# A change to a kernel

A Trainium2 kernel in raw Bass. Each change is traced through the code before it is run; then its result is given, and at the end why.

## The inputs

The reference program's inputs, by name, type and shape:

~~~text
x: float32 [16, 128, 256]
ctx_1024: float32 [16, 128, 256]
mask_1x1xSxS2_if1: int32 [1, 1, 128, 128]
mask_BxSxS2_fk0: float32 [16, 128, 128]
g_xattn: float32 [2]
g_ffn: float32 [2]
L0_xattn_Wq: float32 [256, 256]
L0_xattn_bq: float32 [256]
L0_xattn_Wk: float32 [256, 256]
L0_xattn_bk: float32 [256]
L0_xattn_Wv: float32 [256, 256]
L0_xattn_bv: float32 [256]
L0_xattn_Wo: float32 [256, 256]
L0_xattn_bo: float32 [256]
L0_ffn_Wg: float32 [8, 256, 256]
L0_ffn_Wu: float32 [8, 256, 256]
L0_ffn_Wd: float32 [8, 256, 256]
L0_ffn_Wr: float32 [256, 8]
L0_ffn_temperature: float32 [1]
L1_xattn_Wq: float32 [256, 256]
L1_xattn_bq: float32 [256]
L1_xattn_Wk: float32 [256, 256]
L1_xattn_bk: float32 [256]
L1_xattn_Wv: float32 [256, 256]
L1_xattn_bv: float32 [256]
L1_ffn_wg: float32 [256, 8]
L1_ffn_w1: float32 [8, 256, 1024]
L1_ffn_w2: float32 [8, 1024, 256]
~~~

## The kernel

This version passes the check below. Parts that the changes do not touch are left out, as marked.

~~~python
import math
from contextlib import ExitStack
import numpy as np
import concourse.bass as bass
from concourse import mybir
ALU = mybir.AluOpType
ACT = mybir.ActivationFunctionType
AX = mybir.AxisListType
F32 = mybir.dt.float32
F32R = mybir.dt.float32r
BF16 = mybir.dt.bfloat16
I32 = mybir.dt.int32
P = 128
B, S, D = 16, 128, 256
K2 = D // P
H, DH = 16, 16
T = B * S
GB = 4
G = B // GB
GT = GB * S
UNITS = 2 * B
E = 8
I0 = 256
NF = G * E
GU, W2C = 4 * I0, 6 * I0
HT = 2 * S
NH = B // 2
STEPS = B + 5
# ... lines 29 to 41 left out
C_ID, C_TRI, C_ODD, C_IDX, C_REV, C_TOK, C_OWN = 0, 128, 256, 257, 257 + 128, 257 + 256, 257 + 260
# ... lines 43 to 73 left out
def block_kernel(nc, x, ctxT, maskf, mask0, gx, gf, wa0, bcols, bv0, bo0, w0, wrs, temp, wa1, bv1,
                 w1, w2, const, out, slots):
    with ExitStack() as ctx:
# ... lines 77 to 81 left out
        ps = psum
        MX, ST, TL, GA, UP, DN = 0, 2, 4, 5, 6, 7
        x_all = sb("x_all", B * ROW).rearrange("p (t c) -> p t c", c=ROW)
        cst = sb("cst", C_N)
        ident = cst[:, C_ID:C_ID + P]
# ... lines 87 to 121 left out
        xH = [[w[:, i * K2 * HT:(i + 1) * K2 * HT].rearrange("p (k t) -> p k t", k=K2) for w in xnT_both] for i in range(2)]
# ... lines 123 to 145 left out
        lgT = fcut(GT)
# ... lines 147 to 159 left out
        xn0 = [fcut(D) for _ in range(2)]
# ... lines 161 to 191 left out
        tok_idx = sb("tok_idx", B, I32)
# ... lines 193 to 221 left out
        c_hi, c_lo = sem("ctx_high"), sem("ctx_low")
        ln0, xt_tr, xt_hi, xt_lo = sem("xn_ready"), sem("xn_transposed"), sem("xnT_high"), sem("xnT_low")
        pj_k, pj_v, pj_q = sem("k_projected"), sem("v_projected"), sem("q_projected")
        k_hi, k_lo, k_m = sem("k_high"), sem("k_low"), sem("k_masked")
        v_ok = sem("v_ready")
        q_hi, q_lo, q_mh, q_m = sem("q_high"), sem("q_low"), sem("q_high_masked"), sem("q_low_masked")
# ... lines 228 to 231 left out
        ln1, x1t, x1_hi, x1_lo = sem("xn1_ready"), sem("xn1_transposed"), sem("xn1T_high"), sem("xn1T_low")
# ... lines 233 to 237 left out
        hh, hl, dn, ac = sem("h_high"), sem("h_low"), sem("down_ready"), sem("x_accumulated")
        lg, lgc, lgt = sem("logits_ready"), sem("logits_copied"), sem("logits_transposed")
# ... lines 240 to 285 left out
        def slot_cols(t):
            return t.rearrange("p k (b t) -> p b k t", b=2)
        def in_bank(i):
            return ps[:, i, :].rearrange("p (b k t) -> p b k t", b=2, k=K2)
# ... lines 290 to 295 left out
        def runs(n):
            return 0 <= n < NF
        @block.sync
        def _(sp):
# ... lines 300 to 329 left out
            x_load(2, 4, B)
# ... lines 331 to 333 left out
            for b in range(STEPS):
                for n in experts_of(b):
                    if runs(n) and n + 2 < NF:
# ... lines 337 to 340 left out
                if b % 2 and h + 2 < NH:
                    sp.wait_ge(c_lo, h + 1)
                    ctx0_load(h + 2)
            sp.wait_ge(pv, B)
# ... lines 345 to 365 left out
            sp.wait_ge(c_lo, NH)
# ... lines 367 to 369 left out
            with sp.Fori(0, G - 1) as g:
# ... lines 371 to 373 left out
            sp.wait_ge(c3_lo.sem, c3_lo.total(G))
            sp.wait_ge(s1m.sem, s1m.total(G))
            load4(0, slice(0, 1))
            base_out(G - 1)
            sp.wait_ge(s_disp, 16 * B + 16)
            sp.wait_ge(s_base, 16 * G)
            sp.wait_ge(dsb.sem, dsb.total(G))
            for n, tiles in enumerate((slice(0, 4), slice(4, B))):
                sp.dma_start(xs[:, tiles, :], slots[tiles.start * P:tiles.stop * P, :].rearrange("(t p) c -> p t c", p=P)
                             ).then_inc(s_xs[n], 16)
                if n == 0:
                    load4(1, slice(1, 2))
            with sp.Fori(0, E // 2 - 1) as g:
                for i in range(2):
                    sp.wait_ge(w4_hi.sem, w4_hi.now(g, 2 * i + 2))
                    alone(sp)
                    sp.wait_ge(w4_l1.sem, w4_l1.now(g, i + 1))
                    alone(sp)
                    sp.wait_ge(w4_l2.sem, w4_l2.now(g, i + 1))
                    alone(sp)
                    load4(i, bass.ds(2 * g + 2 + i, 1))
        @block.scalar
        def _(act):
            for s in (c3_hi,):
                s.credit(act)
            def ctx_high(h):
                act.wait_ge(s_c[h % 2], 16 * (h // 2) + 16)
                if h >= 2:
# ... lines 402 to 412 stand in the diff
                    if h >= 2:
                        act.wait_ge(k_m, 2 * (h - 2) + m + 1)
                        act.wait_ge(sc_k, 4 * (h - 1))
                    act.activation(kT[h % 2][0][:, m, :], halves(bank)[:, m, :], ACT.Identity, bias=biasc[:, 2 + m:3 + m]
                                   ).then_inc(k_hi, 1)
            def q_high(h, bank):
                act.wait_ge(pj_q, 2 * h + 2)
                for m in range(2):
                    if h >= 2:
                        act.wait_ge(sc_q, 4 * (h - 1))
                    act.activation(qT[h % 2][:, m, :], halves(bank)[:, m, :], ACT.Identity, bias=biasc[:, m:m + 1]
                                   ).then_inc(q_hi, 1)
                for m in range(2):
                    act.wait_ge(q_hi, 2 * h + m + 1)
                    if h >= 2:
                        act.wait_ge(sc_k, 4 * (h - 1))
                    for r in range(2):
                        act.activation(qM[h % 2][0][:, m, r, :], qT[h % 2][:, m, :], ACT.Copy, scale=parity[:, r:r + 1]
                                       ).then_inc(q_mh, 1)
# ... lines 432 to 437 left out
            def o_copy(b):
# ... lines 439 to 441 left out
                act.activation(oT_raw, ps[:, TL, :].rearrange("p (c q) -> p c q", c=4), ACT.Copy).then_inc(o_raw, 1)
            def o_high(b):
# ... lines 444 to 446 left out
                act.activation(oT[0], front(TL), ACT.Copy).then_inc(oT_hi, 1)
            def x1_high(b):
                act.wait_ge(x1t, b + 1)
                act.activation(xnF[b // GB % 2][0][:, :, b % GB * P:(b % GB + 1) * P], front(TL), ACT.Copy).then_inc(x1_hi, 1)
            def silu(n, m):
# ... lines 452 to 455 left out
                act.activation(gu[i % 2], ps[:, GA, :], ACT.Silu).then_inc(sl, 1)
            def h_high(n, m):
# ... lines 458 to 461 left out
                act.activation(hT[n % 2][0][:, m, :], gu[i % 2], ACT.Copy).then_inc(hh, 1)
            def routing_exps(g):
                act.wait_ge(r_z, g + 1)
                act.activation(rt[2], rt[1], ACT.Exp, scale=-1.0).then_inc(r_inh, 1)
                act.wait_ge(r_dist, g + 1)
                act.activation(rt[4], rt[3], ACT.Exp, scale=-1.0 / 0.1).then_inc(r_in, 1)
                act.activation(rt[5], rt[3], ACT.Exp, scale=-1.0 / 0.3).then_inc(r_out, 1)
            def ctx3_high(g):
                act.wait_ge(s_c3, g * 16 + 16)
                act.wait_ge(pv3.sem, pv3.before(g, 2))
                act.activation(cT[0], c_in, ACT.Copy).then_inc(c3_hi.sem, 1)
            ctx_high(0)
            def weights_high(n):
                m = ORDER0[n]
                act.wait_ge(s_waraw[m], 16)
                act.activation(wa[0][:, m, :, :], wa0_raw[:, m, :, :], ACT.Copy).then_inc(s_wa_hi, 1)
            for n in range(3):
# ... lines 479 to 537 stand in the diff
            def split(g, i, a):
                act.wait_ge(s_raw4[i], 32 * g + 32)
                if not isinstance(g, int) or (g, i) != (0, 0):
                    act.wait_ge(d4.sem, d4.before(g, i + 1))
                act.activation(w4[i][0][:, a, :], raw4[i][:, a, :], ACT.Copy).then_inc(w4_hi.sem, 1)
            def turn3(ga, gb, gn):
                if gb is not None:
                    act.wait_ge(t1.sem, t1.now(gb, 1))
                    act.wait_ge(a1.sem, a1.before(gb, 2))
                    act.activation(p1T, ps[:, 4, :].rearrange("p (b q) -> p b q", b=GB), ACT.Copy).then_inc(p1_ok.sem, 1)
                    if ga is None:
                        act.wait_ge(a1.sem, a1.total(G))
                        split(0, 0, 0)
                if ga is not None:
                    for c in range(2):
                        act.wait_ge(nat.sem, nat.now(ga, 2 * c + 2))
                        act.wait_ge(pq3.sem, pq3.before(ga, 2))
                        act.activation(two_seqs(xnT[0], c), in_bank(2 + c), ACT.Copy).then_inc(na_hi.sem, 1)
# ... lines 556 to 563 left out
                if gb is not None:
                    for c in range(2):
                        act.wait_ge(nbt.sem, nbt.now(gb, 2 * c + 2))
                        act.wait_ge(l1.sem, l1.before(gb, 1))
                        act.activation(two_seqs(xnT_b[0], c), in_bank(6 + c), ACT.Copy).then_inc(nb_hi.sem, 1)
                if gn is not None:
                    ctx3_high(gn)
                if gb is not None:
                    act.wait_ge(l1.sem, l1.now(gb, 1))
                    act.wait_ge(l1t.sem, l1t.before(gb, 1))
                    act.activation(lg1T[0:E, :], ps[0:E, 5, :], ACT.Copy).then_inc(l1c.sem, 1)
# ... lines 575 to 584 left out
            with act.Fori(0, G - 2) as g:
                turn3(g + 1, g, g + 2)
            turn3(G - 1, G - 2, None)
            turn3(None, G - 1, None)
            for s in (di_hi, h1_hi):
                s.credit(act)
            def slots_high(g, i):
                act.wait_ge(xd_t.sem, xd_t.now(g, i + 1))
                act.wait_ge(h1.sem, h1.before(g, 8 * i + 8))
                act.activation(slot_cols(diT[i][0]), in_bank(6 + i), ACT.Copy).then_inc(di_hi.sem, 1)
# ... lines 595 to 599 left out
            def turn(g, last):
                for i in range(2):
                    nxt = (g, 1) if i == 0 else (g + 1, 0)
                    more = i == 0 or not last
                    for f in range(8):
                        hidden(g, i, f)
                        if more and f == 1:
                            split(*nxt, 0)
                    if more:
                        slots_high(*nxt)
                        split(*nxt, 1)
# ... lines 611 to 616 left out
        def _(dve):
# ... lines 618 to 622 left out
            def weights_low(n):
                m = ORDER0[n]
                dve.wait_ge(s_wa_hi, n + 1)
                dve.tensor_tensor(wa[1][:, m, :, :], wa0_raw[:, m, :, :], wa[0][:, m, :, :], ALU.subtract).then_inc(s_wa_lo, 1)
            def constants_ready():
                dve.wait_ge(s_const, 16)
                su.done(dve.tensor_scalar(neg_ident[:, :], ident, -1.0, None, ALU.mult))
# ... lines 630 to 632 left out
                su.done(dve.tensor_scalar(ones_r[:, :], ident, 0.0, 1.0, ALU.mult, ALU.add))
                su.done(dve.tensor_copy(tri_b[:, :], cst[:, C_TRI:C_TRI + P]))
                su.done(dve.tensor_copy(ident_b[:, :], ident))
# ... lines 636 to 641 left out
            def small_ready():
# ... lines 643 to 655 left out
                su.done(dve.tensor_tensor(wr[1][:, :, :, 0:E], wr_raw, wr[0][:, :, :, 0:E], ALU.subtract))
                dve.tensor_scalar(bo0r, bo0r, tgate[:, 0:1], None, ALU.mult).then_inc(s_bo, 1)
                dve.wait_ge(su.sem, su.last)
            def x_of(g, b):
                if isinstance(g, int):
                    return x_all[:, g * GB + b, 0:D]
                return x_all[:, bass.ds(g * GB + b, 1), 0:D].rearrange("p a d -> p (a d)")
            def normalise(b, n, dst, done):
                dve.tensor_scalar(dst, x_all[:, b, 0:D], mv[:, n, 0:1], rstd[:, n:n + 1], ALU.subtract, ALU.mult
                                  ).then_inc(done, 1)
            def norm0(h):
                dve.wait_ge(s_x[min(h, 2)], 16)
                for i in range(2):
                    vs.done(dve.bn_stats(stats[:, i, :], x_all[:, 2 * h + i, 0:D]))
                dve.wait_ge(vs.sem, vs.last)
                for i in range(2):
                    vs.done(dve.bn_aggr(mv[:, i, :], stats[:, i, :]))
                dve.wait_ge(vs.sem, vs.last)
                reciprocal_root(dve, step, mv[:, 0:2, 1:2].rearrange("p n o -> p (n o)"), rstd[:, 0:2], newton[:, 0:2])
                if h:
# ... lines 676 to 684 stand in the diff
                    dve.scalar_tensor_tensor(kT[h % 2][1][:, m, :], halves(bank)[:, m, :], biasc[:, 2 + m:3 + m],
                                             kT[h % 2][0][:, m, :], ALU.add, ALU.subtract).then_inc(k_lo, 1)
            def v_add(h, bank):
                dve.wait_ge(pj_v, h + 1)
                dve.tensor_tensor(v0[h % 2][:, :, :, 0:DH], ps[:, bank, :].rearrange("p (b h d) -> p b h d", b=2, d=DH),
                                  bv0r.rearrange("p (o h d) -> p o h d", o=1, d=DH).to_broadcast([P, 2, H, DH]), ALU.add
                                  ).then_inc(v_ok, 1)
            def q_low(h, bank):
                dve.wait_ge(q_hi, 2 * h + 2)
                for m in range(2):
                    if h:
                        dve.wait_ge(q_m, 4 * (h - 1) + 2 * m + 2)
                    dve.scalar_tensor_tensor(qL[:, m, :], halves(bank)[:, m, :], biasc[:, m:m + 1], qT[h % 2][:, m, :],
                                             ALU.add, ALU.subtract).then_inc(q_lo, 1)
                for m in range(2):
                    dve.wait_ge(q_lo, 2 * h + m + 1)
                    for r in range(2):
                        dve.tensor_scalar(qM[h % 2][1][:, m, r, :], qL[:, m, :], parity[:, r:r + 1], None, ALU.mult
                                          ).then_inc(q_m, 1)
            def maximum(u):
# ... lines 705 to 707 left out
                dve.tensor_reduce(mx[u % 2], ps[:, MX:MX + 2, :].rearrange("p j (h k) -> p (j h) k", k=P), AX.X, ALU.max
                                  ).then_inc(mx_ok, 1)
            def o_normalise(b):
                o_ps = ps[:, TL, :].rearrange("p (h d) -> p h d", d=32)
# ... lines 712 to 718 left out
            def o_low(b):
                dve.wait_ge(oT_hi, b + 1)
                dve.tensor_tensor(oT[1], front(TL), oT[0], ALU.subtract).then_inc(oT_lo, 1)
            def residual(b):
# ... lines 723 to 725 left out
                dve.scalar_tensor_tensor(xo, ps[:, TL, 256:512], tgate[:, 0:1], xo, ALU.mult, ALU.add).then_inc(x1, 1)
# ... lines 727 to 739 left out
            def x1_low(b):
                dve.wait_ge(x1_hi, b + 1)
                sel = slice(b % GB * P, (b % GB + 1) * P)
                dve.tensor_tensor(xnF[b // GB % 2][1][:, :, sel], front(TL), xnF[b // GB % 2][0][:, :, sel], ALU.subtract
                                  ).then_inc(x1_lo, 1)
            def h_mult(n, m):
# ... lines 746 to 748 left out
                dve.tensor_tensor(gu[i % 2], gu[i % 2], ps[:, UP, :], ALU.mult).then_inc(hm, 1)
            def h_low(n, m):
                i = 2 * n + m
                dve.wait_ge(hh, i + 1)
                dve.tensor_tensor(hT[n % 2][1][:, m, :], gu[i % 2], hT[n % 2][0][:, m, :], ALU.subtract).then_inc(hl, 1)
# ... lines 754 to 785 left out
            def routing_z(g):
                dve.wait_ge(lgt, g + 1)
                if g:
                    dve.wait_ge(s_wexp, g)
                dve.tensor_scalar(rt[1], ps[:, MX + 1, 0:GB * E], scal[:, 5:6], -80.0, ALU.mult, ALU.max).then_inc(r_z, 1)
# ... lines 791 to 816 left out
            def x_norm3(g):
                dsa.last = 0
                if isinstance(g, int):
                    dve.wait_ge(ac, 2 * E)
                    dve.wait_ge(x1t, B)
# ... lines 822 to 831 left out
                for b in range(GB):
                    alone(dve)
                    steps.done(dve.bn_aggr(mv3[:, half * GB + b, :], st3[:, half * GB + b, :]))
                dve.wait_ge(steps.sem, steps.now(g, steps.last))
            def root3(steps, g, half):
                sel = slice(half * GB, (half + 1) * GB)
                reciprocal_root(dve, lambda ins: dve.wait_ge(steps.sem, steps.now(g, steps.done(ins))),
                                mv3[:, sel, 1:2].rearrange("p n o -> p (n o)"), rstd3[:, sel], newton3[:, sel])
            def normalise3(g, b, half, xn3, turned, sig):
                n = half * GB + b
                if b == 0:
                    dve.wait_ge(turned.sem, turned.before(g, GB))
                dve.tensor_scalar(xn3[b], x_of(g, b), mv3[:, n, 0:1], rstd3[:, n:n + 1], ALU.subtract, ALU.mult
                                  ).then_inc(sig.sem, 1)
            weights_low(0)
            norm0(0)
            constants_ready()
            weights_low(1)
# ... lines 850 to 856 stand in the diff
            dve.wait_ge(su.sem, su.last)
# ... lines 858 to 878 stand in the diff
                if 1 <= b <= B:
                    residual(b - 1)
                if runs(fa - 1):
                    accumulate(fa - 1, 1)
                if runs(fa):
# ... lines 884 to 893 stand in the diff
                    h_mult(fb, 0)
                if runs(fb - 1):
# ... lines 896 to 918 stand in the diff
                s.credit(dve)
            dve.wait_ge(ac, 2 * NF)
            def turn3(ga, gb, gn):
                dsb.last = 0
                def seqb(ins):
                    dve.wait_ge(dsb.sem, dsb.now(gb, dsb.done(ins)))
                if gb is not None:
                    dve.wait_ge(e1.sem, e1.now(gb, GB))
                    seqb(dve.reciprocal(gsc, sum1))
                    seqb(dve.tensor_scalar(gsc, gsc, tgate[:, 1:2], None, ALU.mult))
                if ga is not None:
                    for c in range(2):
                        dve.wait_ge(na_hi.sem, na_hi.now(ga, c + 1))
                        dve.tensor_tensor(two_seqs(xnT[1], c), in_bank(2 + c), two_seqs(xnT[0], c), ALU.subtract
                                          ).then_inc(na_lo.sem, 1)
                if gb is not None:
                    for b in range(GB):
# ... lines 936 to 950 left out
                if gb is not None:
# ... lines 952 to 955 left out
                    for c in range(2):
                        dve.wait_ge(nb_hi.sem, nb_hi.now(gb, c + 1))
                        dve.tensor_tensor(two_seqs(xnT_b[1], c), in_bank(6 + c), two_seqs(xnT_b[0], c), ALU.subtract
# ... lines 959 to 974 left out
                def pick_expert():
# ... lines 976 to 981 left out
                    dve.tensor_tensor(r3[2], lp, over8(top), ALU.subtract).then_inc(ex1.sem, 1)
# ... lines 983 to 1012 left out
            with dve.Fori(0, G - 2) as g:
                turn3(g + 1, g, g + 2)
            turn3(G - 1, G - 2, None)
            turn3(None, G - 1, None)
# ... lines 1017 to 1025 left out
            def slots_low(g, i):
                dve.wait_ge(di_hi.sem, di_hi.now(g, i + 1))
                dve.tensor_tensor(slot_cols(diT[i][1]), in_bank(6 + i), slot_cols(diT[i][0]), ALU.subtract
                                  ).then_inc(di_lo.sem, 1)
            def split_w2(g, i):
                dve.wait_ge(w4_hi.sem, w4_hi.now(g, 2 * i + 2))
                dve.tensor_tensor(w4[i][1][:, 1, :], raw4[i][:, 1, :], w4[i][0][:, 1, :], ALU.subtract).then_inc(w4_l2.sem, 1)
            def hidden_low(g, i, f):
                dve.wait_ge(h1_hi.sem, h1_hi.now(g, 8 * i + f + 1))
                dve.scalar_tensor_tensor(h4[i][1][:, f, :], ps[:, f % 4, 0:CAP], 0.0, h4[i][0][:, f, :], ALU.max, ALU.subtract
# ... lines 1036 to 1047 left out
            def turn(g, last):
                for i in range(2):
                    nxt = (g, 1) if i == 0 else (g + 1, 0)
                    more = i == 0 or not last
                    if more:
                        if i == 1:
                            dve.wait_ge(s_xs[1], 16)
                        slots_norm(*nxt)
                    for f in range(8):
                        hidden_low(g, i, f)
                    if more:
                        slots_low(*nxt)
                        split_w2(*nxt)
# ... lines 1061 to 1069 left out
        def _(pe):
            for s in (nat, pv3):
                s.credit(pe)
            THREE = ((0, 0), (0, 1), (1, 0))
            def product(dst, left, right, last_of=None):
                n = 0
                for k in range(K2):
                    for i, j in THREE:
                        mm = pe.matmul(dst, left(i, k), right(j, k), start=(n == 0), stop=(n == 3 * K2 - 1))
                        n += 1
                return mm
            def k_project(h, bank):
                pe.wait_ge(c_hi, h + 1)
                pe.wait_ge(c_lo, h + 1)
                for m in range(2):
                    product(ps[:, bank, m * HT:(m + 1) * HT], lambda i, k: wa[i][:, 1, k, m * P:(m + 1) * P],
                            lambda j, k: cH[h % 2][j][:, k, :]).then_inc(pj_k, 1)
            def v_project(h, bank):
                pe.wait_ge(c_lo, h + 1)
                for s in range(2):
# ... lines 1090 to 1100 stand in the diff
                for m in range(2):
                    product(ps[:, bank, m * HT:(m + 1) * HT], lambda i, k: wa[i][:, 0, k, m * P:(m + 1) * P],
                            lambda j, k: xH[h % 2][j][:, k, :]).then_inc(pj_q, 1)
            def hide_for_max(u):
                if u:
                    pe.wait_ge(mx_ok, u)
                if u % 8 == 3 and u > 8:
                    pe.wait_ge(r_z, u // 8)
                for j in range(2):
                    pe.matmul(ps[:, MX + j, :], ident_b[:, :], hide[:, 0:1, :].to_broadcast([P, 4, P]), start=True, stop=False,
                              skip_group_check=True)
            def hide_shifted(u):
                if u:
                    pe.wait_ge(ex, u)
                for j in range(2):
                    pe.matmul(ps[:, ST + j, :], ident_b[:, :], hide[:, 1:2, :].to_broadcast([P, 4, P]), start=True, stop=False,
                              skip_group_check=True)
            def scores_for_max(u):
# ... lines 1119 to 1123 left out
                for m in range(2):
                    for j in range(2):
                        r = 32 * (2 * gp + j)
                        mm = pe.matmul(ps[:, MX + j, m * 256:(m + 1) * 256], qT[h % 2][r:r + 32, m, t:t + P],
                                       kM[h % 2][r:r + 32, m, :, t:t + P], start=False, stop=True, skip_group_check=True)
                mm.then_inc(sc_q, 1)
            def scores_shifted(u):
                b, gp = u // 2, u % 2
                h, t = b // 2, b % 2 * P
                if u % 4 == 0:
                    pe.wait_ge(k_lo, 2 * h + 2)
# ... lines 1135 to 1138 left out
                        for j in range(2):
                            r = 32 * (2 * gp + j)
                            pe.matmul(ps[:, ST + j, m * 256:(m + 1) * 256], kT[h % 2][i][r:r + 32, m, t:t + P],
                                      qM[h % 2][jj][r:r + 32, m, :, t:t + P], start=False, stop=False, skip_group_check=True)
            def shift(u):
                pe.wait_ge(dg, u + 1)
                for j in range(2):
                    mm = pe.matmul(ps[:, ST + j, :], ones_r[:, :], diag[:, 4 * j:4 * j + 4, :],
                                   start=False, stop=True, skip_group_check=True)
                mm.then_inc(sc_k, 1)
            def scores(u):
                if u + 1 < UNITS:
                    hide_for_max(u + 1)
                hide_shifted(u)
                if u + 1 < UNITS:
                    scores_for_max(u + 1)
                scores_shifted(u)
                shift(u)
# ... lines 1157 to 1166 stand in the diff
                        c = 2 * gp + j
                        for s in range(4):
                            head = (s // 2) * 8 + c * 2 + s % 2
                            mm = pe.matmul(ps[32 * s:32 * s + 32, TL, c * P:(c + 1) * P], v0[h % 2][:, b % 2, head, :],
                                           probs[gp][:, 4 * j + s, :], start=True, stop=True, skip_group_check=True)
                mm.then_inc(pv, 1)
            def o_transpose(b):
                pe.wait_ge(o_raw, b + 1)
                for c in range(4):
                    mm = pe.transpose(ps[:, TL, c * P:(c + 1) * P], oT_raw[:, c, :], ident)
                mm.then_inc(o_tr, 1)
            def o_back(b):
                pe.wait_ge(o_n, b + 1)
                for k in range(K2):
                    mm = pe.transpose(ps[:, TL, k * P:(k + 1) * P], o_tok[:, k * P:(k + 1) * P], ident)
                mm.then_inc(o_nt, 1)
            def out_project(b):
                pe.wait_ge(oT_lo, b + 1)
                product(ps[:, TL, 256:512], lambda i, k: oT[i][:, k, :], lambda j, k: wa[j][:, 3, k, :]).then_inc(wo, 1)
            def x1_transpose(b):
                pe.wait_ge(ln1, b + 1)
                for k in range(K2):
                    mm = pe.transpose(ps[:, TL, k * P:(k + 1) * P], xn1[:, k * P:(k + 1) * P], ident)
                mm.then_inc(x1t, 1)
            def gate_up(n, m):
                g, i = n // E, 2 * n + m
                if m == 0:
                    pe.wait_ge(gu_lo, n + 1)
                    if n % E == 0:
                        pe.wait_ge(x1_lo, GB * g + GB)
                if i:
                    pe.wait_ge(sl, i)
                product(ps[:, GA, :], lambda a, k: w2s[n % 2][a][:, k * I0 + m * P:k * I0 + (m + 1) * P],
# ... lines 1200 to 1202 left out
                product(ps[:, UP, :], lambda a, k: w2s[n % 2][a][:, 2 * I0 + k * I0 + m * P:2 * I0 + k * I0 + (m + 1) * P],
                        lambda c, k: xnF[g % 2][c][:, k, :]).then_inc(up, 1)
            def down(n, half):
                if half == 0:
                    pe.wait_ge(d_lo, n + 1)
                    pe.wait_ge(hl, 2 * n + 2)
                if 2 * n + half:
                    pe.wait_ge(ac, 2 * n + half)
                for j in range(2):
                    t = 2 * half + j
                    mm = product(ps[:, DN, j * D:(j + 1) * D], lambda a, k: hT[n % 2][a][:, k, t * P:(t + 1) * P],
                                 lambda c, k: w2s[n % 2][c][:, GU + k * D:GU + (k + 1) * D])
                mm.then_inc(dn, 1)
            def logits0(g):
                pe.wait_ge(mx_ok, min(UNITS, 2 * GB * (g + 1) + 3))
                product(ps[:, MX, :], lambda i, k: wr[i][:, 0, k, :], lambda j, k: xnF[g % 2][j][:, k, :]).then_inc(lg, 1)
            def logits0_transpose(g):
                pe.wait_ge(lgc, g + 1)
                for t in range(GB):
                    mm = pe.transpose(ps[:, MX + 1, t * E:(t + 1) * E], lgT[0:E, t * P:(t + 1) * P], ident[0:E, 0:E])
                mm.then_inc(lgt, 1)
# ... lines 1224 to 1248 stand in the diff
                    o_back(b - 1)
                if runs(fa - 1):
                    down(fa - 1, 0)
                if runs(fa):
                    gate_up(fa, 1)
                if 1 <= b <= B:
                    out_project(b - 1)
                if runs(fa - 1):
                    down(fa - 1, 1)
                if b < B:
# ... lines 1259 to 1292 stand in the diff
                s.credit(pe)
            pe.wait_ge(sl, 2 * NF)
            pe.wait_ge(hm, 2 * NF)
            pe.wait_ge(x1_lo, B)
            pe.wait_ge(r_z, G)
            pe.wait_ge(s_wa1_lo, 1)
            def turn3(ga, gb):
                def transposes3(g, b, xn3, bank, sig, done):
                    pe.wait_ge(sig.sem, sig.now(g, b + 1))
                    for k in range(K2):
                        mm = pe.transpose(ps[:, bank + b // 2, (b % 2) * 256 + k * P:(b % 2) * 256 + (k + 1) * P],
                                          xn3[b][:, k * P:(k + 1) * P], ident)
                    mm.then_inc(done.sem, 1)
                if gb is not None:
                    for b in range(GB):
                        pe.wait_ge(e1.sem, e1.now(gb, b + 1))
                        mm = pe.transpose(ps[:, 4, b * P:(b + 1) * P], sc1[:, b, :], ident)
                    mm.then_inc(t1.sem, 1)
# ... lines 1311 to 1323 left out
                if gb is not None:
# ... lines 1325 to 1328 left out
                    for b in range(GB):
                        mm = pe.matmul(ps[:, 6 + b // 2, (b % 2) * D:(b % 2 + 1) * D], p1T[:, b, :], v1[:, b, :], start=True, stop=True)
                        if b % 2:
                            mm.then_inc(a1.sem, 1)
                if ga is not None:
# ... lines 1334 to 1337 left out
                    for c in range(2):
                        for i in range(2):
                            b = 2 * c + i
                            mm = product(ps[:, 2 + c, i * D:(i + 1) * D], lambda i, k: cT[i][:, k, b * P:(b + 1) * P],
                                         lambda j, k: wa[j][:, 2, k, :])
                        mm.then_inc(pv3.sem, 1)
# ... lines 1344 to 1350 left out
                if ga is not None:
# ... lines 1352 to 1356 left out
                    for b in range(GB):
                        for k in range(2):
                            mm = pe.matmul(ps[:, 4, b * P:(b + 1) * P], q1[:, k, b * P:(b + 1) * P], k1[:, k, b * P:(b + 1) * P],
                                           start=(k == 0), stop=(k == 1))
                    mm.then_inc(s1.sem, 1)
# ... lines 1362 to 1366 left out
                if gb is not None:
                    pe.wait_ge(l1c.sem, l1c.now(gb, 1))
                    alone(pe)
                    for b in range(GB):
                        mm = pe.transpose(ps[:, 5, b * E:(b + 1) * E], lg1T[0:E, b * P:(b + 1) * P], ident[0:E, 0:E])
                    mm.then_inc(l1t.sem, 1)
# ... lines 1373 to 1382 left out
            with pe.Fori(0, G - 1) as g:
                turn3(g + 1, g)
            turn3(None, G - 1)
            for s in (xd_t, h1, d4):
                s.credit(pe)
            def slots_transposed(g, i):
                pe.wait_ge(xd_ok.sem, xd_ok.now(g, 2 * i + 2))
                pe.wait_ge(di_lo.sem, di_lo.before(g, i + 1))
                for j in range(2):
                    for k in range(K2):
                        mm = pe.transpose(ps[:, 6 + i, j * 256 + k * P:j * 256 + (k + 1) * P], xd[j][:, k * P:(k + 1) * P], ident)
                mm.then_inc(xd_t.sem, 1)
# ... lines 1395 to 1404 left out
            def down4(g, i):
# ... lines 1406 to 1408 left out
                for j in range(2):
                    for f in range(8):
                        if j == 0:
                            pe.wait_ge(h1_lo.sem, h1_lo.now(g, 8 * i + f + 1))
                        for n, (a, b) in enumerate(THREE):
                            mm = pe.matmul(ps[:, 4 + i, j * D:(j + 1) * D], h4[i][a][:, f, j * P:(j + 1) * P],
                                           w4[i][b][:, 1, f * D:(f + 1) * D], start=(f == 0 and n == 0), stop=(f == 7 and n == 2))
                mm.then_inc(d4.sem, 1)
# ... lines 1417 to 1428 left out
        def _(pool):
            for s in (c3_lo, w4_l1, out_left):
                s.credit(pool)
            def ctx0_low(h):
                pool.wait_ge(c_hi, h + 1)
                pool.tensor_tensor(cH[h % 2][1], c_half[h % 2], cH[h % 2][0], ALU.subtract).then_inc(c_lo, 1)
# ... lines 1435 to 1449 left out
            def gate_up_split(n):
# ... lines 1451 to 1456 left out
                pool.tensor_tensor(w2s[i][1][:, 0:GU], raw[i][:, 0:GU], w2s[i][0][:, 0:GU], ALU.subtract).then_inc(gu_lo, 1)
            def down_split(n):
# ... lines 1459 to 1463 left out
                pool.tensor_tensor(w2s[i][1][:, GU:W2C], raw[i][:, GU:W2C], w2s[i][0][:, GU:W2C], ALU.subtract
# ... lines 1465 to 1479 left out
            for b in range(STEPS):
                fa, fb = experts_of(b)
                nxt = (b + 1) // 2 + 1
                if b < B:
                    diagonals(2 * b + 1)
                if runs(fa):
                    down_split(fa)
                if b % 2 and nxt < NH:
                    ctx0_low(nxt)
                if runs(fb) and fb:
                    gate_up_split(fb)
                if b < B:
                    x_with_bias(b)
                if b + 1 < B:
                    diagonals(2 * b + 2)
                if runs(fb) and fb:
                    down_split(fb)
                if b % 2 and nxt < NH:
                    k_masks(nxt)
# ... lines 1499 to 1501 left out
                elif runs(fb + 1):
                    gate_up_split(fb + 1)
            pool.wait_ge(s_wa1, 16)
            pool.wait_ge(wo, B)
            pool.tensor_copy(wa[0][:, 0:3, :, :], wa1_raw).then_inc(s_wa1_hi, 1)
            pool.wait_ge(s_wa1_hi, 1)
            pool.tensor_tensor(wa[1][:, 0:3, :, :], wa1_raw, wa[0][:, 0:3, :, :], ALU.subtract).then_inc(s_wa1_lo, 1)
            def split_w1(g, i):
                pool.wait_ge(w4_hi.sem, w4_hi.now(g, 2 * i + 1))
                pool.tensor_tensor(w4[i][1][:, 0, :], raw4[i][:, 0, :], w4[i][0][:, 0, :], ALU.subtract).then_inc(w4_l1.sem, 1)
            def ctx_low(g):
                pool.wait_ge(c3_hi.sem, c3_hi.now(g, 1))
                pool.tensor_tensor(cT[1], c_in, cT[0], ALU.subtract).then_inc(c3_lo.sem, 1)
# ... lines 1515 to 1521 left out
            for g in range(1, G):
# ... lines 1523 to 1525 left out
            dispatch(G - 2)
            split_w1(0, 0)
            dispatch(G - 1)
# ... lines 1529 to 1572 left out
def kernel(**inputs):
# ... lines 1574 to 1581 left out
    out = nc.dram_tensor("out", (B, S, D), F32, kind="ExternalOutput").ap()
# ... lines 1583 to 1586 left out
~~~

## The check

Each version is built for the chip and then run in the instruction-level simulator with its race detector on. The run must end, and the outputs must be finite and agree with the reference within bounds. A version can fail by a data race, a semaphore race, a deadlock, NaN or inf, wrong values, a read of memory that it has not written, or a refusal by the build. The simulator fills memory that was never written with NaN and refuses most reads of bytes that still belong to an earlier tile.

## Change 1, to the kernel above

~~~diff
--- before.py
+++ after.py
@@ -402,11 +402,11 @@
                     act.wait_ge(pj_k, 2 * (h - 2) + 2)
                     act.wait_ge(pj_v, h - 1)
                 act.activation(cH[h % 2][0], c_half[h % 2], ACT.Copy).then_inc(c_hi, 1)
-            def xn_high(h):
+            def xn_high(h, bank):
                 act.wait_ge(xt_tr, h + 1)
                 if h >= 2:
                     act.wait_ge(pj_q, 2 * (h - 2) + 2)
-                act.activation(slot_cols(xH[h % 2][0]), in_bank(TL), ACT.Copy).then_inc(xt_hi, 1)
+                act.activation(slot_cols(xH[h % 2][0]), in_bank(bank), ACT.Copy).then_inc(xt_hi, 1)
             def k_high(h, bank):
                 act.wait_ge(pj_k, 2 * h + 2)
                 for m in range(2):
@@ -479,59 +479,69 @@
                 weights_high(n)
             act.wait_ge(s_small, 16 * 8)
             k_high(0, GA)
-            xn_high(0)
+            xn_high(0, TL)
             weights_high(3)
             act.wait_ge(s_setup.sem, 6)
             q_high(0, DN)
             ctx_high(1)
             k_high(1, GA)
-            xn_high(1)
+            xn_high(1, TL)
             act.activation(tgate[:, :], scal[:, 0:4], ACT.Tanh).then_inc(s_tanh, 1)
             for b in range(STEPS):
                 fa, fb = experts_of(b)
+                nxt = (b + 1) // 2 + 1
+                ahead = nxt < NH
                 if 1 <= b <= B:
                     o_copy(b - 1)
-                if b % 2 and (b + 1) // 2 + 1 < NH:
-                    ctx_high((b + 1) // 2 + 1)
+                if b % 2 and ahead:
+                    ctx_high(nxt)
                 if b < B:
                     if b == 0:
                         act.wait_ge(s_wa_lo, 4)
                     exponential(2 * b)
+                if b < GB and b % 2 == 0:
+                    q_high(nxt, GA)
                 if runs(fa):
                     silu(fa, 0)
                 if 1 <= b <= B:
                     o_high(b - 1)
+                if b < GB and b % 2:
+                    xn_high(nxt, UP)
                 if runs(fa):
                     h_high(fa, 0)
                     silu(fa, 1)
                     h_high(fa, 1)
+                if 1 <= b <= B:
+                    x1_high(b - 1)
                 if b < B:
                     exponential(2 * b + 1)
-                if 1 <= b <= B:
-                    x1_high(b - 1)
+                if b < GB and b % 2:
+                    k_high(nxt, GA)
                 if b == STEPS - 2:
                     ctx3_high(0)
                 if runs(fb):
                     silu(fb, 0)
-                if b % GB == 0 and b:
+                routed = b % GB == 0 and b and b // GB <= G
+                if routed:
                     g = b // GB - 1
-                    if g < G:
-                        act.wait_ge(lg, g + 1)
-                        if g:
-                            act.wait_ge(lgt, g)
-                        act.activation(lgT[0:E, :], ps[0:E, MX, :], ACT.Copy).then_inc(lgc, 1)
+                    act.wait_ge(lg, g + 1)
+                    if g:
+                        act.wait_ge(lgt, g)
+                    act.activation(lgT[0:E, :], ps[0:E, MX, :], ACT.Copy).then_inc(lgc, 1)
                 if runs(fb):
                     h_high(fb, 0)
-                if b % 2 and (b + 1) // 2 + 1 < NH:
-                    k_high((b + 1) // 2 + 1, TL)
-                if b % 2 == 0 and b // 2 + 1 < NH:
-                    q_high(b // 2 + 1, TL)
+                if b >= GB and ahead:
+                    if b % 2:
+                        k_high(nxt, TL)
+                    else:
+                        q_high(nxt, TL)
                 if runs(fb):
                     silu(fb, 1)
+                if b >= GB and ahead and b % 2:
+                    xn_high(nxt, TL)
+                if runs(fb):
                     h_high(fb, 1)
-                if b % 2 and (b + 1) // 2 + 1 < NH:
-                    xn_high((b + 1) // 2 + 1)
-                if b % GB == 0 and b and b // GB <= G:
+                if routed:
                     routing_exps(b // GB - 1)
             for s in (w4_hi, na_hi, nb_hi, k1_ok, q1_ok, e1, p1_ok, l1c, r1e):
                 s.credit(act)
@@ -676,9 +686,9 @@
                     dve.wait_ge(xt_tr, h)
                 for i in range(2):
                     normalise(2 * h + i, i, xn0[i], ln0)
-            def xn_low(h):
+            def xn_low(h, bank):
                 dve.wait_ge(xt_hi, h + 1)
-                dve.tensor_tensor(slot_cols(xH[h % 2][1]), in_bank(TL), slot_cols(xH[h % 2][0]), ALU.subtract).then_inc(xt_lo, 1)
+                dve.tensor_tensor(slot_cols(xH[h % 2][1]), in_bank(bank), slot_cols(xH[h % 2][0]), ALU.subtract).then_inc(xt_lo, 1)
             def k_low(h, bank):
                 dve.wait_ge(k_hi, 2 * h + 2)
                 for m in range(2):
@@ -850,7 +860,7 @@
             weights_low(2)
             dve.wait_ge(s_small, 16 * 8)
             k_low(0, GA)
-            xn_low(0)
+            xn_low(0, TL)
             values_ready()
             v_add(0, UP)
             weights_low(3)
@@ -858,21 +868,30 @@
             q_low(0, DN)
             norm0(1)
             k_low(1, GA)
-            xn_low(1)
+            xn_low(1, TL)
             maximum(0)
             small_ready()
             for b in range(STEPS):
                 fa, fb = experts_of(b)
+                nxt = (b + 1) // 2 + 1
+                ahead = nxt < NH
                 if b < B:
                     maximum(2 * b + 1)
+                if b < GB and b % 2 == 0:
+                    q_low(nxt, GA)
                 if 1 <= b <= B:
                     o_normalise(b - 1)
+                if b < GB:
+                    if b % 2:
+                        xn_low(nxt, UP)
+                    else:
+                        v_add(nxt, UP)
                 if runs(fa):
                     h_mult(fa, 0)
+                if 1 <= b <= B:
+                    o_low(b - 1)
                 if runs(fa - 1):
                     accumulate(fa - 1, 0)
-                if 1 <= b <= B:
-                    o_low(b - 1)
                 if runs(fa):
                     h_low(fa, 0)
                     h_mult(fa, 1)
@@ -884,10 +903,10 @@
                     h_low(fa, 1)
                 if b + 1 < B:
                     maximum(2 * b + 2)
-                if b % 2 and (b + 1) // 2 + 1 < NH:
-                    norm0((b + 1) // 2 + 1)
                 if 1 <= b <= B:
                     x1_low(b - 1)
+                if b < GB and b % 2:
+                    k_low(nxt, GA)
                 if b == STEPS - 2:
                     x_norm3(0)
                 if runs(fb):
@@ -896,23 +915,27 @@
                     accumulate(fb - 1, 0)
                 if runs(fb):
                     h_low(fb, 0)
-                if b % 2 and (b + 1) // 2 + 1 < NH:
-                    k_low((b + 1) // 2 + 1, TL)
-                if b % 2 == 0 and b // 2 + 1 < NH:
-                    q_low(b // 2 + 1, TL)
+                if b >= GB and ahead:
+                    if b % 2:
+                        k_low(nxt, TL)
+                    else:
+                        q_low(nxt, TL)
                 if runs(fb):
                     h_mult(fb, 1)
                 routed = b % GB == 0 and b and b // GB <= G
                 if routed:
                     routing_z(b // GB - 1)
+                if b >= GB and ahead:
+                    if b % 2:
+                        xn_low(nxt, TL)
+                    else:
+                        v_add(nxt, TL)
+                if runs(fb):
+                    h_low(fb, 1)
                 if runs(fb - 1):
                     accumulate(fb - 1, 1)
-                if runs(fb):
-                    h_low(fb, 1)
-                if b % 2 and (b + 1) // 2 + 1 < NH:
-                    xn_low((b + 1) // 2 + 1)
-                if b % 2 == 0 and b // 2 + 1 < NH:
-                    v_add(b // 2 + 1, TL)
+                if b % 2 == 0 and b // 2 + 2 < NH:
+                    norm0(b // 2 + 2)
                 if routed:
                     routing(b // GB - 1)
             for s in (nb, na_lo, nb_lo, v1_ok, s1m, m1, x3, ex1, oh1, dest, dsm, dsb):
@@ -1090,11 +1113,11 @@
                     mm = product(ps[:, bank, s * D:(s + 1) * D], lambda i, k: cH[h % 2][i][:, k, s * P:(s + 1) * P],
                                  lambda j, k: wa[j][:, 2, k, :])
                 mm.then_inc(pj_v, 1)
-            def xn_transpose(h):
+            def xn_transpose(h, bank):
                 pe.wait_ge(ln0, 2 * h + 2)
                 for s in range(2):
                     for k in range(K2):
-                        mm = pe.transpose(ps[:, TL, s * 256 + k * P:s * 256 + (k + 1) * P], xn0[s][:, k * P:(k + 1) * P], ident)
+                        mm = pe.transpose(ps[:, bank, s * 256 + k * P:s * 256 + (k + 1) * P], xn0[s][:, k * P:(k + 1) * P], ident)
                 mm.then_inc(xt_tr, 1)
             def q_project(h, bank):
                 pe.wait_ge(xt_lo, h + 1)
@@ -1157,10 +1180,12 @@
             def values(b):
                 h = b // 2
                 pe.wait_ge(ex, 2 * b + 2)
-                pe.wait_ge(v_ok, min(h + 2, NH) if b % 2 == 0 else h + 1)
+                pe.wait_ge(v_ok, min(h + 2, NH) if b % 2 == 0 and b >= GB else h + 1)
                 if b:
                     pe.wait_ge(x1_lo, b)
-                if b % 2 and h + 2 < NH:
+                else:
+                    pe.wait_ge(xt_lo, 2)
+                if b % 2 and b >= GB and h + 2 < NH:
                     pe.wait_ge(xt_lo, h + 3)
                 for gp in range(2):
                     for j in range(2):
@@ -1224,25 +1249,45 @@
             pe.wait_ge(s_wa_lo, 1)
             k_project(0, GA)
             pe.wait_ge(s_const, 16)
-            xn_transpose(0)
+            xn_transpose(0, TL)
             pe.wait_ge(s_wa_lo, 2)
             v_project(0, UP)
             pe.wait_ge(s_wa_lo, 3)
             q_project(0, DN)
             pe.wait_ge(k_lo, 2)
             k_project(1, GA)
-            xn_transpose(1)
+            xn_transpose(1, TL)
             pe.wait_ge(s_setup.sem, 8)
             hide_for_max(0)
             scores_for_max(0)
+            def first_piece(b, bank):
+                h = (b + 1) // 2 + 1
+                if b % 2:
+                    k_project(h, bank)
+                else:
+                    q_project(h, bank)
+            def second_piece(b, bank):
+                h = (b + 1) // 2 + 1
+                if b % 2:
+                    xn_transpose(h, bank)
+                else:
+                    v_project(h, bank)
             for b in range(STEPS):
                 fa, fb = experts_of(b)
+                nxt = (b + 1) // 2 + 1
                 if 1 <= b <= B:
                     values(b - 1)
                 if b < B:
                     scores(2 * b)
+                if b < GB and b % 2 == 0:
+                    pe.wait_ge(k_lo, b + 4)
+                    first_piece(b, GA)
                 if 1 <= b <= B:
                     o_transpose(b - 1)
+                if b < GB:
+                    pe.wait_ge(v_ok, (b + 1) // 2 + 1)
+                    pe.wait_ge(xt_lo, b // 2 + 2)
+                    second_piece(b, UP)
                 if runs(fa):
                     gate_up(fa, 0)
                 if 1 <= b <= B:
@@ -1259,34 +1304,33 @@
                     scores(2 * b + 1)
                 if 1 <= b <= B:
                     x1_transpose(b - 1)
+                if b < GB and b % 2:
+                    pe.wait_ge(q_lo, b + 3)
+                    first_piece(b, GA)
+                if b == GB:
+                    pe.wait_ge(k_lo, 2 * nxt + 2)
+                    pe.wait_ge(xt_lo, nxt + 1)
                 if runs(fb):
                     gate_up(fb, 0)
                 routed = b % GB == 0 and b and b // GB <= G
                 if routed:
                     pe.wait_ge(x1_lo, b)
                     logits0(b // GB - 1)
-                nxt = (b + 1) // 2 + 1
-                if nxt < NH:
-                    if b:
-                        pe.wait_ge(x1_lo, b)
-                    if b % 2:
-                        k_project(nxt, TL)
-                    else:
-                        pe.wait_ge(xt_lo, nxt + 1)
-                        q_project(nxt, TL)
+                if b >= GB and nxt < NH:
+                    pe.wait_ge(x1_lo, b)
+                    first_piece(b, TL)
                 if runs(fb - 1):
                     down(fb - 1, 0)
                 if runs(fb):
                     gate_up(fb, 1)
                 if routed:
                     logits0_transpose(b // GB - 1)
-                if nxt < NH:
+                if b >= GB and nxt < NH:
                     if b % 2:
                         pe.wait_ge(k_lo, 2 * nxt + 2)
-                        xn_transpose(nxt)
                     else:
                         pe.wait_ge(q_lo, 2 * nxt + 2)
-                        v_project(nxt, TL)
+                    second_piece(b, TL)
                 if runs(fb - 1):
                     down(fb - 1, 1)
             for s in (nbt, pk3, pq3, s1, t1, a1, l1, l1t, loc1):
~~~

### Trace

1. The diff by hunk.
 - ACT `xn_high` takes a bank.
 - ACT loop: for b<4, q_high and k_high use GA and xn_high uses UP. `x1_high` moves ahead of `exponential(2*b+1)`, and the late TL pieces are reordered around silu and h_high.
 - DVE `xn_low` takes a bank, and its loop gets the same bank split. `o_low` goes ahead of `accumulate(fa-1,0)`, `h_low(fb,1)` ahead of `accumulate(fb-1,1)`, and `norm0` moves to even b with index b//2+2.
 - PE `xn_transpose` takes a bank.
 - `values` gets changed v_ok and xt_lo waits.
 - PE loop: `first_piece` and `second_piece` run early in GA/UP for b<4 and in TL from b=4. New waits guard the banks.

2. Which pieces run? nxt=(b+1)//2+1 gives 1,2,2,3,3,4 for b=0..5. Before the loop come k, xn, v and q of 0, then k and xn of 1. Then b=0: q1,v1; b=1: xn2,k2; b=2: q2,v2; b=3: xn3,k3; b=4: q3,v3; b=5: k4,xn4; b=12: q7,v7. Each index runs once, in ascending order, on all three engines. `ahead` and the PE's `nxt < NH` agree.

3. Is GA free at each early write? b=0: `pe.wait_ge(k_lo, b + 4)` is 4, which is k_low(1). b=1: `q_lo, b + 3` is 4, q_low(1). b=2: k_lo 6, k_low(2). b=3: q_lo 6, q_low(2). Each low reader waited for its ACT reader (`k_hi, 2*h+2` or `q_hi, 2*h+2`), so one DVE count covers both engines.

4. Is UP free? The wait `v_ok, (b+1)//2+1` gives 1,2,2,3, and `xt_lo, b//2+2` gives 2,2,3,3. b=1 follows v_add(1), at count 2. b=2 follows xn_low(2), at count 3. b=3 follows v_add(2), at count 3. `xn_low` waits for xt_hi, so the ACT reader is covered too.

5. Does the first expert meet these banks too early? `experts_of` is left out. The printed `x1_lo, GB*g+GB` makes gate_up(0) need four x1 tiles. PE issues x1_transpose(3) at b=4, before `gate_up(fb,0)`, so an earlier call would hang the original as well. At b=4 the new waits are k_lo 8 (k_low(3)) and xt_lo 4 (xn_low(3)). Those are the last users of GA and UP, so both banks are clear before gate_up.

6. TL. values(0) used to wait for v_ok 2. Its preceding TL user is now xn(1), closed by `xt_lo, 2`. values(1..3) follow x1_transpose, closed by `x1_lo, b`. At b=4, q_project(3,TL) waits for x1_lo 4 and internally for xt_lo 4, then v_project waits for q_lo 8. values(4) asks v_ok 4, which is v_add(3). values(5) asks xt_lo 5, which is xn_low(4) from loop b=5. values(11) asks xt_lo 8, from b=11. values(14) asks min(9,8)=8, v_add(7) from b=12. Data needs are also met: values(2) asks v_ok 2, and v_add(1) gives it at b=0.

7. Can `norm0` at the new place starve or overrun? It runs with 2,3,4,5,6,7 at b=0,2,4,6,8,10. norm0(2) waits for xt_tr 2, given before the loop. norm0(3) waits for 3, given at b=1. norm0(4) waits for 4, given at b=3. xn_transpose(2) needs ln0 6, available at the end of DVE b=0; b=11 needs ln0 16, given at b=10. The s_x[2] load is issued by SP before its loop. The internal `vs` waits travel with the function. Reading x one step sooner only widens the gap to the Pool's bias add.

8. Operand buffers. xn_high(2) at b=1 needs pj_q 2, q_project(0). xn_high(3) at b=3 needs pj_q 4, q_project(1) from b=0. v_add(2) overwrites v0[0] at b=2; PE issued values(1) at the top of b=2, ahead of v_project(2). The Trainium skill (TensorE page) states that matmuls complete in program order, so pj_v 3 implies that those reads ended. q_high(2) waits for sc_q 4 and sc_k 4. DVE writes qM[0][1] after q_hi, itself after pj_q, and q_project(2) was issued after shift(3). k_high(2) waits for sc_k 4, met by scores(3), which precedes k_project(2) at b=1. cH at h=2 is guarded by pj_k 2 and pj_v 1, both given before the loop.

9. Does b=0 wait in a circle? PE scores(0) needs mx_ok 1, then q1 and v1, then scores(1) needs mx_ok 2 and ex 1. DVE does maximum(1) before q_low(1); ACT does exponential(0) before q_high(1). Both are served before either blocks.

10. b=1. PE: values(0), scores(2), o_transpose, xn_transpose(2), o_back, out_project, scores(3), x1_transpose, k_project(2). ACT: o_copy, ctx_high(2), exponential(2), o_high, xn_high(2), x1_high(0), exponential(3), k_high(2). DVE: maximum(3), o_normalise, xn_low(2), o_low. xn_low waits for ACT behind o_high, which needs o_back, which needs only the o_normalise already done. The chain ends there.

11. Is `x1_high` before exponential(2b+1) a cycle? x1_transpose follows scores(2b+1), whose hide_shifted waits for `ex, u`=2b+1, i.e. exponential(2b), already issued. The diagonal for 2b+1 is what shift(2b+1) itself waits for, so it cannot hang on exponential(2b+1) without hanging the original. DVE's residual needs wo, issued before that score unit. silu and h_high of fa stand ahead of x1_high, so DVE's h_low(fa,1) is served. It closes.

12. b=2 and b=3. q_project(2) waits for k_lo 6 from the tail of DVE b=1 and xt_lo 3. v_project(2) needs c_lo 3 from Pool b=1. DVE q_low(2) precedes o_normalise(1), and PE q_project precedes o_transpose(1). At b=3, k_project(3) needs c_lo 4; Pool does ctx0_low(3) just after diagonals(7), which scores(7) already required.

13. A late trip, b=5. PE: gate_up(fb,0), k4, down(fb-1,0), gate_up(fb,1), wait k_lo 10, xn4, down(fb-1,1). DVE: h_mult, accumulate(…,0), h_low, k_low, h_mult(…,1), xn_low, h_low(…,1), accumulate(…,1). ACT: h_high(…,0), k_high, silu(…,1), xn_high, h_high(…,1). All follow the PE order, except that DVE has accumulate(…,0) ahead of k_low while PE issues k4 ahead of down(fb-1,0); PE waits for k_lo only after both. down(fb-1,1) needs only the earlier accumulate of half 0. At b=8, logits0_transpose precedes v_add on PE, and routing_z precedes it on DVE. o_low before accumulate(fa-1,0) likewise needs only o_back, issued before down(fa-1,0).

14. The riskiest new access is expert 0 writing GA and UP after the early pieces, closed by `k_lo, 2*nxt+2`=8 and `xt_lo, nxt+1`=4. Bodies left out (maximum, diagonals, k_masks, x_with_bias) keep their own waits, and every signal they could need arrives no later than before. No fault was found, so the forecast is a pass.

Verdict before the run: it passes the check (chance of passing: 88 in 100).

### Result

The version passed the check. It also gave the right result on a Trainium2 chip.

## Why change 1 passed

A near version deadlocked:

~~~text
DeadlockException: Deadlock detected!
simulate(): machine quiescent with 36 timeline(s) still parked — deadlock:
  core 0 I-1663: parked on SemWait { wait: SyncWait { sync_type: semaphore, id: 128, ant_name: Some("k_high"), wait_mode: sem_ge_imm, wait_value: Some(6), wait_reg: None }, receive_overhead_ns: 7 }
  core 0 I-355: parked on SemWait { wait: SyncWait { sync_type: semaphore, id: 139, ant_name: Some("scores_shifted"), wait_mode: sem_ge_imm, wait_value: Some(4), wait_reg: None }, receive_overhead_ns: 8 }
[cut]
~~~

From that version to this one:

~~~diff
--- before.py
+++ after.py
@@ -500,9 +500,6 @@
                         act.wait_ge(s_wa_lo, 4)
                     exponential(2 * b)
-                if b < GB:
-                    if b % 2:
-                        k_high(nxt, GA)
-                    else:
-                        q_high(nxt, GA)
+                if b < GB and b % 2 == 0:
+                    q_high(nxt, GA)
                 if runs(fa):
                     silu(fa, 0)
@@ -519,4 +516,6 @@
                 if b < B:
                     exponential(2 * b + 1)
+                if b < GB and b % 2:
+                    k_high(nxt, GA)
                 if b == STEPS - 2:
                     ctx3_high(0)
@@ -879,9 +878,6 @@
                 if b < B:
                     maximum(2 * b + 1)
-                if b < GB:
-                    if b % 2:
-                        k_low(nxt, GA)
-                    else:
-                        q_low(nxt, GA)
+                if b < GB and b % 2 == 0:
+                    q_low(nxt, GA)
                 if 1 <= b <= B:
                     o_normalise(b - 1)
@@ -910,4 +906,6 @@
                 if 1 <= b <= B:
                     x1_low(b - 1)
+                if b < GB and b % 2:
+                    k_low(nxt, GA)
                 if b == STEPS - 2:
                     x_norm3(0)
@@ -1282,8 +1280,6 @@
                 if b < B:
                     scores(2 * b)
-                if b < GB:
-                    pe.wait_ge(k_lo, 2 * (b // 2) + 4)
-                    if b:
-                        pe.wait_ge(q_lo, 2 * ((b + 1) // 2) + 2)
+                if b < GB and b % 2 == 0:
+                    pe.wait_ge(k_lo, b + 4)
                     first_piece(b, GA)
                 if 1 <= b <= B:
@@ -1309,7 +1305,10 @@
                 if 1 <= b <= B:
                     x1_transpose(b - 1)
+                if b < GB and b % 2:
+                    pe.wait_ge(q_lo, b + 3)
+                    first_piece(b, GA)
                 if b == GB:
-                    pe.wait_ge(k_lo, 2 * nxt)
-                    pe.wait_ge(xt_lo, nxt)
+                    pe.wait_ge(k_lo, 2 * nxt + 2)
+                    pe.wait_ge(xt_lo, nxt + 1)
                 if runs(fb):
                     gate_up(fb, 0)
~~~

The fragile place is the first `k_high(2, GA)` at b=1. For h=2 it waits `act.wait_ge(sc_k, 4 * (h - 1))`, a count of 4. Only `shift(3)` brings that, inside `scores(2 * b + 1)`. The line that keeps it right is the late `if b < GB and b % 2: k_high(nxt, GA)` after `exponential(2 * b + 1)`, with `k_low` moved late on DVE too.

The near version called `k_high` ahead of `o_high(0)` and `k_low` ahead of `o_normalise(0)`. The message names both waits. "scores_shifted" at 4 is likely ACT in `k_high(2)`, and "k_high" at 6 is likely DVE in `k_low(2)` (`2 * h + 2`). PE reaches `scores(3)` only after `o_back(0)`, which waits for `o_n` from `o_normalise(0)`, and `out_project(0)`, which follows `o_high(0)`. So the third side of the ring is PE, though its line is cut from the message.

Early `q_high` is safe: h=1 has no such wait, and `q_high(2)` at b=2 needs `sc_k` 4, issued at b=1. At b=3 the late `k_high(3)` needs 8, given by `shift(7)` in the same trip. The deciding rule comes from the code: each engine runs its waits in program order. The chip also gave the right result for this version; the near version on a chip is not run.

The trace in hindsight. The forecast was right. Step 8 decided it: "k_high(2) waits for sc_k 4, met by scores(3)", with step 10's b=1 order. Step 14 is false in "arrives no later than before": for b<4 `maximum(2 * b + 2)`, whose `mx_ok` `diagonals(2 * b + 2)` needs, now stands behind `q_low` and `v_add`, or `xn_low`, on DVE. Apart from those bodies, `exponential(2 * b + 1)` now stands behind `x1_high(b - 1)`, so `ex` 2b+2 comes behind `x1_transpose(b - 1)`. Step 11 shows that this move of `exponential(2 * b + 1)` closes no ring. Step 14 also ranked expert 0's entry to GA and UP as riskiest, while the near run broke at `k_high(2)`; its counts 8 and 4 recount correctly. `sc_k` 8 for `k_high(3)` was not worked out. Step 13 puts `v_add` on PE at b=8; the PE call there is `v_project`, and the order it claims holds for that call. Steps 5, 7, 11 and 14 leaned on left-out bodies; the pass settles those doubts for the simulator, and the chip gave the right result.

To carry over. When a projection's evacuation is moved earlier in the in-order queues of a pipelined kernel, check each buffer-reuse count it waits for, and whether the instruction giving that count needs work queued behind the moved call on any engine.
